# A change to a kernel

A Trainium2 kernel in raw Bass. Each change is traced through the code before it is run; then its result is given, and at the end why.

## The inputs

From the reference program:

~~~python
kernel_name = 'mk_conv_preact_d4_conv_nhwc128_r4_915453'
~~~

The reference program's inputs, by name, type and shape:

~~~text
x: float32 [16, 28, 28, 32]
L0_conv_w_qkv: float32 [32, 96]
L0_conv_b_qkv: float32 [96]
L0_conv_w_proj: float32 [32, 32]
L0_conv_b_proj: float32 [32]
L1_conv_w1: float32 [4, 8, 8]
L1_conv_dw: float32 [3, 3, 1, 32]
L1_conv_in_proj_w: float32 [64, 32]
L1_conv_conv1d_w: float32 [32, 3]
L1_conv_conv1d_b: float32 [32]
L1_conv_x_proj_w: float32 [24, 32]
L1_conv_dt_proj_w: float32 [32, 8]
L1_conv_dt_proj_b: float32 [32]
L1_conv_A_log: float32 [32, 8]
L1_conv_D_param: float32 [32]
L1_conv_out_proj_w: float32 [32, 32]
L1_conv_gamma: float32 [32]
L1_conv_beta: float32 [32]
L1_conv_w2: float32 [4, 8, 8]
L1_conv_wout: float32 [4, 8, 8]
L2_conv_Wa1: float32 [32, 16]
L2_conv_ba1: float32 [16]
L2_conv_Wa2: float32 [32, 16]
L2_conv_ba2: float32 [16]
L2_conv_Wb1: float32 [32, 16]
L2_conv_bb1: float32 [16]
L2_conv_Wb2: float32 [32, 16]
L2_conv_bb2: float32 [16]
L2_conv_ln2_g: float32 [16]
L2_conv_ln2_b: float32 [16]
L2_conv_Wg: float32 [32, 32]
L2_conv_bg: float32 [32]
L2_conv_Wz: float32 [16, 32]
L2_conv_bz: float32 [32]
L3_conv_Wix: float32 [32, 32]
L3_conv_Wim: float32 [32, 32]
L3_conv_Wfx: float32 [32, 32]
L3_conv_Wfm: float32 [32, 32]
L3_conv_Wcx: float32 [32, 32]
L3_conv_Wcm: float32 [32, 32]
L3_conv_Wox: float32 [32, 32]
L3_conv_Wom: float32 [32, 32]
L3_conv_bi: float32 [1, 32]
L3_conv_bf: float32 [1, 32]
L3_conv_bc: float32 [1, 32]
L3_conv_bo: float32 [1, 32]
~~~

## The kernel

This version passes the check below. Parts that the changes do not touch are left out, as marked.

~~~python
import numpy as np
import concourse.bass as bass
from concourse import mybir
from contextlib import ExitStack
F32 = mybir.dt.float32
BF16 = mybir.dt.bfloat16
ALU = mybir.AluOpType
ACT = mybir.ActivationFunctionType
AX = mybir.AxisListType
P = 128
B, H, W, C = 16, 28, 28, 32
G = P // C
J = B // G
T = H * W
N = J * T
SP = 7
LP = T // SP
WS = 7
WT = WS * WS
WP = 64
NH, HD = 4, 8
NW = W // WS
ST = WS * W
NS = N // ST
R, DS = 8, 8
C2 = 16
HT = T // 2
EPS = 1e-5
SCALE = HD ** -0.5
(U_Q, U_K, U_V, U_P, U_A, U_B, U_G, U_X, U_M) = (0, 1, 2, 3, 4, 5, 6, 7, 11)
(U_Z, U_X2, U_WO, U_OUT, U_U, U_CV, U_DL, NU) = (15, 16, 17, 18, 19, 22, 31, 32)
def build(nc, a, out):
    ctx = ExitStack()
    with ctx:
        def sb(name, shape, stack=ctx, dtype=F32):
            return stack.enter_context(nc.sbuf_tensor(name, shape, dtype))
        def sem(name):
            return ctx.enter_context(nc.semaphore(name))
        X = sb("X", [P, N])
        XN = sb("XN", [P, J * 30 * 30])
        BD = sb("BD", [P, NU, P])
        WBC = sb("WBC", [P, 2, 3 * C])
        sel = sb("sel", [3 * C, DS, P], ctx, BF16)
        ident = sb("ident", [P, P])
        bd = sb("bd", [P, G])
        m16 = sb("m16", [P, 16])
        mask8 = sb("mask8", [P, NH])
        m8 = sb("m8", [P, 8])
        maskz = sb("maskz", [P, G])
        WZ = sb("WZ", [P, 2, P])
        VB = sb("VB", [P, P])
        BL = sb("BL", [3, G, C])
        half3 = sb("half3", [3, 1])
        BAB = sb("BAB", [P, 2, C])
        epsc = sb("epsc", [P, 1])
        vec = sb("vec", [P, 16])
        (V_BQ, V_BK, V_BV, V_BP, V_CB, V_DTB, V_D, V_GA, V_BE, V_BG, V_BZ, V_LG, V_BQS, V_BZF, V_BO) = range(15)
        lnb = sb("lnb", [C2, 1])
        Aneg = sb("Aneg", [P, DS])
        W4 = sb("W4", [P, NU, C])
        wzraw = sb("wzraw", [P, C])
        wzs = sb("wzs", [P, C])
# ... lines 63 to 66 left out
        pairs = [ctx.enter_context(nc.psum_tensor(f"pair{i}", [P, 2, 512], F32)) for i in range(4)]
        banks = [pairs[i // 2][:, i % 2, :] for i in range(8)]
        TRB = 5
        setup = ExitStack()
        NB = sb("NB", [P, 18, C], setup)
        TB = sb("TB", [P, 18, C], setup)
        W8 = sb("W8", [P, 3, 8], setup)
        W8X = sb("W8X", [P, C], setup)
        DW = sb("DW", [P, 9], setup)
        C1 = sb("C1", [P, 3], setup)
        AL = sb("AL", [P, DS], setup)
        AE = sb("AE", [P, DS], setup)
        WIN = sb("WIN", [P, 1, C], setup)
# ... lines 80 to 82 left out
        XT = sb("XT", [P, J, G, SP, C], raw)
        XS = sb("XS", [P, J, SP, G, C], raw)
# ... lines 85 to 93 left out
        PT = sb("PT", [P, 2, 2, 2, P], att)
        AO = sb("AO", [P, 2, ST], att)
# ... lines 96 to 101 left out
        NA = 4
        S1 = sb("S1", [P, T + 2], ssm)
        DL = sb("DL", [P, 2, T], ssm)
# ... lines 105 to 108 left out
        NHC = 4
# ... lines 110 to 112 left out
        US = sb("US", [P, J, T], ssm)
        ZS = sb("ZS", [P, J, T], ssm)
        X2 = sb("X2", [P, J, T], ssm)
        YA = sb("YA", [P, 2, T], ssm)
        DU = sb("DU", [P, T], ssm)
# ... lines 118 to 126 left out
        XR = sb("XR", [P, 2, H, J, 32], tri)
# ... lines 128 to 133 left out
        ZT = sb("ZT", [P, 14 * P], tri)
        Gt = sb("Gt", [P, J, T], tri)
        Y = sb("Y", [P, J, T], tri)
# ... lines 137 to 139 left out
        gates = sb("gates", [P, 2, 5, 112], rec)
        hst = sb("hst", [P, 2, 112], rec)
        prods = sb("prods", [P, 2, 112], rec)
# ... lines 143 to 156 left out
        s_hf = sem("s_hf")
# ... lines 158 to 162 left out
        s_xn = sem("s_xn")
        def sems(names):
            return [sem(n) for n in names.split()]
        qk_d, v_r, s_r, t_r, av_r, pj_r, q_r, k_r, exp_r, ring_r = sems("qk_d v_r s_r t_r av_r pj_r q_r k_r exp_r ring_r")
        xw_r, km_r, pn_r, max_r, sub_r, sum_r, rec_r, ao_r, x1_r = sems("xw_r km_r pn_r max_r sub_r sum_r rec_r ao_r x1_r")
        PRODUCTS = "conv x2 u z delta xB xC out var wout".split()
        p_ = {n: sem("p_" + n) for n in PRODUCTS + ["B", "C"]}
        c_ = {n: sem("c_" + n) for n in PRODUCTS}
        a_e, a_u, a_l, a_w, a_da, a_rs = sems("a_e a_u a_l a_w a_da a_rs")
        v_b, v_s, v_c, v_cc, v_dl, v_du, v_y1, v_y2, v_nt1 = sems("v_b v_s v_c v_cc v_dl v_du v_y1 v_y2 v_nt1")
        g_ya, g_ml, g_cw, g_mid, g_low, g_nt0, g_nt2, s1z = sems("g_ya g_ml g_cw g_mid g_low g_nt0 g_nt2 s1z")
        t_pr, t_g, t_z, t_t, t_o, t_sg, t_gd, t_za, t_q, t_r1, t_r2 = sems("t_pr t_g t_z t_t t_o t_sg t_gd t_za t_q t_r1 t_r2")
        t_te, t_xr, t_p1, t_zc, t_c, t_v, t_n, t_y, t_x3, t_pp, t_zz = sems("t_te t_xr t_p1 t_zc t_c t_v t_n t_y t_x3 t_pp t_zz")
        r_z, r_zo, r_t, r_x, r_g, r_go, r_th = sems("r_z r_zo r_t r_x r_g r_go r_th")
        r_in, r_1, r_c, r_h, r_te, r_o = sems("r_in r_1 r_c r_h r_te r_o")
        s_out = [sem("s_out0"), sem("s_out1")]
        block = ctx.enter_context(nc.Block())
        def strip(s):
            return bass.ds(s * ST, ST)
        def windows(ap):
            return ap.rearrange("p (r w c) -> p w r c", r=WS, w=NW)
        def bcast(ap, axis, n):
            ap = ap.unsqueeze(axis)
            shape = list(ap.shape)
            shape[axis] = n
            return ap.broadcast_to(shape)
        def flat(buf):
            return buf[:, :, :].rearrange("p b t -> p (b t)")
        def evac_in(eng, q):
            n, stop = 4 * q, 4 * q + 4
            while n < stop:
                j, s = divmod(n, SP)
                m = min(stop - n, SP - s)
                src = banks[q][:, LP * (n % 4):LP * (n % 4 + m)].rearrange("p (s t) -> p s t", s=m)
                dst = X[:, T * j:T * j + T].rearrange("p (t s) -> p s t", s=SP)[:, s:s + m]
                ins = (eng.activation(dst, src, ACT.Copy) if eng is nc.scalar else eng.tensor_copy(dst, src))
                n += m
            ins.then_inc(s_ev, 1)
        def halves(ap):
            return ap.rearrange("p (h t) -> p h t", h=2)
        PAIR = dict(B=0, C=1, conv=2, u=2, delta=2, xC=2, xB=3, wout=3, out=3, var=3, z=3, x2=3)
        def result(name):
            return pairs[PAIR[name]][:, :, 0:HT]
        FACTORS = (0, 1, 4, 5)
        LAST = (6, 7, 2, 3)
        def take_z(eng, g, columns):
            first = 4 - 4 * (g % 2)
            for b in columns:
                dst = Zc[32 * b:32 * b + H, :, C2 * g:C2 * g + C2].rearrange("p j c -> p c j")
                src = banks[first + b][32 * b:32 * b + H, 0:448].rearrange("p (c j) -> p c j", c=C2)
                ins = eng.activation(dst, src, ACT.Copy) if eng is nc.scalar else eng.tensor_copy(dst, src)
            return ins
        def parts(i):
            return [b if 0 <= b < J else None for b in (i + 2, i + 1, i, i - 1, i - 2)]
        def upper(ap):
            return ap.bitcast(BF16).rearrange("p (t two) -> p t two", two=2)[:, :, 1]
        SSM_STEPS = range(-2, J + 2)
        def rep(dram, off, rows, cols, stride):
            return bass.AP(dram.tensor, off, [[0, G], [stride, rows], [1, cols]])
        loads = {}
        def load(eng, dst, src, stage=1):
            s = s_wp if eng is nc.gpsimd else s_w[stage]
            eng.dma_start(dst, src).then_inc(s, 16)
            loads[s.name] = loads.get(s.name, 0) + 1
        def col(eng, k, name, off=0, stage=1):
            load(eng, vec[:, k:k + 1], bass.AP(a[name].tensor, off, [[0, G], [1, C], [1, 1]]), stage)
        def loaded(eng, stage):
            for s in (s_w[stage], s_wp)[0:2 - min(stage, 1)]:
                eng.wait_ge(s, 16 * loads[s.name])
        @block.sync
        def _(eng):
# ... lines 234 to 257 left out
            def w4(u, name, cols=C, stride=C, c0=0):
                load(eng, W4[:, u, c0:c0 + cols], rep(a[name], 0, C, cols, stride), 2)
# ... lines 260 to 263 left out
            for k, m in enumerate("oifc"):
                w4(U_X + k, f"L3_conv_W{m}x")
                w4(U_M + k, f"L3_conv_W{m}m")
            load(eng, wzraw[:, :], bass.AP(a["L2_conv_Wz"].tensor, 0, [[0, 8], [C, C2], [1, C]]), 2)
            with nc.allow_non_contiguous_dma(reason="small per-channel vectors"):
                col(eng, V_BG, "L2_conv_bg", stage=2)
                col(eng, V_BO, "L3_conv_bo", stage=2)
                load(eng, vec[:, V_LG:V_LG + 1], bass.AP(a["L2_conv_ln2_g"].tensor, 0, [[0, 8], [1, C2], [1, 1]]), 2)
            for k, m in enumerate(("ba1", "ba2", "bb1", "bb2")):
                load(eng, BAB[:, k // 2, C2 * (k % 2):C2 * (k % 2) + C2], bass.AP(a["L2_conv_" + m].tensor, 0, [[0, P], [1, C2]]), 2)
            for k, m in enumerate("ifc"):
                load(eng, BL[k:k + 1, :, :], bass.AP(a["L3_conv_b" + m].tensor, 0, [[0, 1], [0, G], [1, C]]), 2)
            ov = out.rearrange("b h w c -> (b h w c)").rearrange("(r p c) -> p r c", p=112, c=C)
            def store(t, par):
                eng.wait_ge(r_o, t + 1)
                eng.dma_start(ov[:, bass.ds(t * 4, 4), :], Os[:, par]).then_inc(s_out[par], 16)
            with eng.Fori(0, H // 2) as it:
                store(it * 2, 0)
                store(it * 2 + 1, 1)
            for p_ in range(2):
                eng.wait_ge(s_out[p_], 16 * (H // 2))
        @block.gpsimd
        def _(eng):
            eng.memset(NB[:, 16:18, :], 0.0).then_inc(s_z0, 1)
            eng.memset(ident[:, :], 0.0).then_inc(s_mk, 1)
            for m in (bd, m16, m8):
                eng.memset(m[:, :], 1.0).then_inc(s_mk, 1)
            eng.wait_ge(s_mk, 4)
            eng.affine_select(out=ident[:, :], in_=ident[:, :], compare_op=ALU.not_equal, fill=1.0,
                              base=0, pattern=[[-1, P]], channel_multiplier=1).then_inc(s_mk, 1)
            for m, w, n in ((bd, 32, G), (m16, 8, 16), (m8, 16, 8)):
                eng.affine_select(out=m[:, :], in_=m[:, :], compare_op=ALU.is_ge, fill=0.0,
                                  base=0, pattern=[[-w, n]], channel_multiplier=1).then_inc(s_mk, 1)
            eng.memset(half3[:, :], 0.5).then_inc(s_hf, 1)
            eng.wait_ge(s_hf, 1)
            eng.affine_select(out=half3[:, :], in_=half3[:, :], compare_op=ALU.not_equal, fill=1.0,
                              base=-2, pattern=[[0, 1]], channel_multiplier=1).then_inc(s_hf, 1)
            eng.wait_ge(s_mk, 8)
            for m, w, n in ((bd, 32, G), (m16, 8, 16), (m8, 16, 8)):
                eng.affine_select(out=m[:, :], in_=m[:, :], compare_op=ALU.is_ge, fill=0.0,
                                  base=w - 1, pattern=[[w, n]], channel_multiplier=-1).then_inc(s_mk, 1)
            with nc.allow_non_contiguous_dma(reason="small per-channel vectors"):
                for k in range(3):
                    col(eng, V_BQ + k, "L0_conv_b_qkv", C * k, stage=0)
                col(eng, V_BP, "L0_conv_b_proj", stage=0)
            eng.wait_ge(s_ev, 8)
# ... lines 310 to 312 left out
            def pool_att(s, par):
# ... lines 314 to 330 left out
                if cur:
                    for g in range(G):
                        eng.wait_ge(rec_r, 4 * s + g + 1)
                        pg = Pr[:, par, g, :, 0:WT]
                        eng.tensor_tensor(pg, pg, bcast(rc[:, g, :], 2, WT), ALU.mult).then_inc(pn_r, 1)
            for s in (-1, 0, 1, 2):
                pool_att(s, s % 2)
# ... lines 338 to 345 left out
            def pool_ssm(i):
                f, k, c, m, w = parts(i)
                def add(n):
                    if c is None:
                        return
                    eng.wait_ge(v_c, DS * c + n + 1)
                    if n > 1:
                        eng.wait_ge(g_ya, (DS - 1) * c + n - 1)
                    y = YA[:, c % 2, :]
                    eng.tensor_tensor(y, y, hC[:, n % NHC, :], ALU.add).then_inc(g_ya, 1)
                def split(s, name):
                    if k is None:
                        return
                    eng.wait_ge(c_[name], k + 1)
                    two, one = BCf[0:2 * C, k % 2, s, :], BCf[0:C, k % 2, s, :]
                    eng.tensor_tensor(two, two, upper(two), ALU.subtract).then_inc(g_mid, 1)
                    eng.wait_ge(g_mid, 2 * k + s + 1)
                    eng.tensor_tensor(one, one, upper(one), ALU.subtract).then_inc(g_low, 1)
                if w is not None and w < J - 1:
                    eng.wait_ge(v_nt1, w + 1)
# ... lines 366 to 404 left out
        def _(eng):
            chain = [0]
            def link(ins):
                chain[0] += 1
                ins.then_inc(s_a, 1)
                eng.wait_ge(s_a, chain[0])
# ... lines 411 to 416 left out
            def gn(layer):
                eng.wait_ge(s_mv, layer + 1)
                if layer:
                    eng.wait_ge(s_xn, J * layer)
                link(eng.activation(lnv[:, :], mv[:, :, 1], ACT.Ln, bias=epsc[:, 0:1]))
                eng.activation(rstd[:, :], lnv[:, :], ACT.Exp, scale=-0.5).then_inc(s_rs, 1)
            gn(0)
            loaded(eng, 0)
            eng.wait_ge(s_mk2, 2)
            def act_att(s, par):
# ... lines 427 to 431 left out
                if nxt:
# ... lines 433 to 435 left out
                    eng.activation(Qw[:, np_, :, 0:WT].rearrange("p w (r c) -> p w r c", r=WS),
                                   windows(banks[4][:, 0:ST]), ACT.Identity,
                                   bias=vec[:, V_BQS:V_BQS + 1], scale=SCALE).then_inc(q_r, 1)
                    if not fixed or s >= 1:
                        eng.wait_ge(km_r, s)
                    eng.activation(Ks[:, np_].rearrange("p w (r c) -> p w r c", r=WS),
                                   windows(banks[4][:, ST:2 * ST]), ACT.Identity,
                                   bias=vec[:, V_BK:V_BK + 1]).then_inc(k_r, 1)
                for g in range(G):
                    if prv:
# ... lines 446 to 480 left out
            def act_ssm(i):
                f, k, c, m, w = parts(i)
                q = None if k is None else k % 2
                def decays(*states):
                    if c is None:
                        return
                    for n in states:
                        if DS * c + n >= NA:
                            eng.wait_ge(v_s, DS * c + n - NA + 1)
                        eng.activation(dA[:, n % NA, :], DL[:, c % 2, :], ACT.Exp, scale=Aneg[:, n:n + 1]).then_inc(a_da, 1)
                if c is not None:
                    eng.wait_ge(v_dl, c + 1)
                decays(0, 1)
                if k is not None:
# ... lines 495 to 497 left out
                    eng.activation(halves(sp[:, SP_E, :]), result("delta"), ACT.Abs, bias=vec[:, V_DTB:V_DTB + 1])
                    eng.activation(halves(sp[:, SP_M, :]), result("delta"), ACT.Relu, bias=vec[:, V_DTB:V_DTB + 1]).then_inc(c_["delta"], 1)
                    for s, name in enumerate(("xB", "xC")):
                        eng.wait_ge(p_[name], k + 1)
# ... lines 502 to 504 left out
                if k is not None:
                    eng.wait_ge(c_["delta"], k + 1)
                    eng.activation(sp[:, SP_E, :], sp[:, SP_E, :], ACT.Exp, scale=-1.0).then_inc(a_e, 1)
                decays(2, 3)
                if k is not None:
                    eng.wait_ge(a_e, k + 1)
                    eng.activation(sp[:, SP_U, :], sp[:, SP_E, :], ACT.Identity, bias=1.0).then_inc(a_u, 1)
                if m is not None:
                    eng.wait_ge(p_["out"], m + 1)
# ... lines 514 to 522 left out
                if m is not None:
                    eng.wait_ge(p_["var"], m + 1)
                    eng.activation(halves(lv[:, :]), result("var"), ACT.Ln, bias=epsc[:, 0:1]).then_inc(c_["var"], 1)
                if k is not None:
                    eng.wait_ge(a_l, k + 1)
                    eng.activation(sp[:, SP_W, :], sp[:, SP_L, :], ACT.Exp, scale=-1.0).then_inc(a_w, 1)
                if m is not None:
                    eng.wait_ge(c_["var"], m + 1)
                    eng.activation(rs[:, :], lv[:, :], ACT.Exp, scale=-0.5).then_inc(a_rs, 1)
                decays(6, 7)
                if f is not None:
# ... lines 534 to 539 left out
                    eng.wait_ge(p_["u"], f + 1)
                    eng.activation(halves(US[:, f, :]), result("u"), ACT.Silu, bias=vec[:, V_CB:V_CB + 1]).then_inc(c_["u"], 1)
                    eng.wait_ge(p_["z"], f + 1)
                    eng.activation(halves(ZS[:, f, :]), result("z"), ACT.Silu).then_inc(c_["z"], 1)
# ... lines 544 to 550 left out
            for n in range(14):
# ... lines 552 to 555 left out
                if 3 <= n < 11:
                    m = n - 3
                    eng.wait_ge(t_g, m + 1)
                    eng.activation(flat(Gt)[:, m * HT:(m + 1) * HT], banks[2 + m % 2][:, 0:HT], ACT.Sigmoid,
                                   bias=vec[:, V_BG:V_BG + 1]).then_inc(t_gd, 1)
            for g in range(G):
                eng.wait_ge(t_z, g + 1)
# ... lines 563 to 568 left out
            eng.wait_ge(t_v, G)
            eng.activation(zst[:, 2], zst[:, 1], ACT.Ln, bias=epsc[:, 0:1], scale=1.0 / C2).then_inc(t_r1, 1)
            eng.wait_ge(t_r1, 1)
            eng.activation(zst[:, 3], zst[:, 2], ACT.Exp, scale=-0.5).then_inc(t_r2, 1)
            for n in range(4):
                eng.wait_ge(t_t, n + 1)
                m = min(4, 14 - 4 * n) * P
                eng.activation(ZT[:, 512 * n:512 * n + m], banks[4 + n % 2][:, 0:m], ACT.Copy).then_inc(t_te, 1)
            gn(3)
            def act_step(t, par):
                eng.wait_ge(r_z, t + 1)
                if not isinstance(t, int) or t >= 2:
                    eng.wait_ge(r_h, t - 1)
                eng.activation(gates[:, par, 1:4].rearrange("p k n -> p (k n)"), banks[par][:, 0:336], ACT.Tanh).then_inc(r_g, 1)
                eng.wait_ge(r_zo, t + 1)
                eng.activation(gates[:, par, 0, :], banks[6 + par][:, 0:112], ACT.Tanh, bias=vec[:, V_BO:V_BO + 1]).then_inc(r_go, 1)
                eng.wait_ge(r_c, t + 1)
                eng.activation(tcn[:, :], gates[:, 1 - par, 4, :], ACT.Tanh, scale=0.5).then_inc(r_th, 1)
            act_step(0, 0)
            act_step(1, 1)
            with eng.Fori(1, H // 2) as it:
                act_step(it * 2, 0)
                act_step(it * 2 + 1, 1)
        @block.tensor
        def _(eng):
            eng.wait_ge(s_mk, 11)
# ... lines 595 to 603 left out
            def pe_att(s, par):
# ... lines 605 to 628 left out
                if nxt:
# ... lines 630 to 635 left out
                    eng.matmul(banks[4][:, 0:ST], BD[:, U_Q, :], XN[:, strip(s + 1)], start=True, stop=True)
                    eng.matmul(banks[4][:, ST:2 * ST], BD[:, U_K, :], XN[:, strip(s + 1)], start=True, stop=True).then_inc(qk_d, 1)
                def project():
                    eng.wait_ge(ao_r, s - 1)
                    if nxt:
                        eng.wait_ge(k_r, s + 2)
                    elif s > NS:
                        eng.wait_ge(x1_r, NS - 1)
                    eng.matmul(banks[4][:, 0:ST], BD[:, U_P, :], AO[:, par, :], start=True, stop=True).then_inc(pj_r, 1)
                last = fixed and s == NS
                base = 6 * (s - 1) + 4 - (2 if last else 0)
                def transposes(g):
                    eng.wait_ge(pn_r, 4 * (s - 1) + g + 1)
                    if g == 0:
                        eng.wait_ge(ring_r, base if last else base - 2)
                    elif g == 1:
                        eng.wait_ge(ring_r, base)
                    else:
                        eng.wait_ge(ring_r, base + g - 1)
                    bk = banks[5 + (par + 1 + g) % 2]
                    for k in range(4):
# ... lines 657 to 659 left out
                def av(g):
                    eng.wait_ge(ring_r, base + g + 1)
                    if g == 0 and (not fixed or s >= 2):
                        eng.wait_ge(ao_r, s - 1)
                    for w in range(NW):
                        for e in range(2):
                            ins = eng.matmul(banks[7][C * g:C * g + C, WT * w:WT * w + WT], Vst[:, np_, w, g, e, :],
                                             PT[:, g % 2, w // 2, e, 64 * (w % 2):64 * (w % 2) + WT],
                                             start=(e == 0), stop=(e == 1))
                    ins.then_inc(av_r, 1)
# ... lines 670 to 688 left out
                if nxt:
                    eng.wait_ge(xw_r, s + 2)
                    if prv:
                        eng.wait_ge(ring_r, base + 3)
                    for w in range(NW):
                        ins = eng.matmul(banks[5 + (par + 1) % 2][:, P * w:P * w + P], xw[:, np_, w].rearrange("p u k -> p (u k)"),
# ... lines 695 to 707 left out
            def claim(name):
                last = [n for n in order if PAIR[n] == PAIR[name]]
                if last:
                    eng.wait_ge(c_[last[-1]], order.count(last[-1]))
                order.append(name)
            def product(name, w, rhs):
                claim(name)
                for h in range(2):
                    ins = eng.matmul(result(name)[0:w.shape[-1], h, :], w, rhs[:, HT * h:HT * h + HT], start=True, stop=True)
                ins.then_inc(p_[name], 1)
# ... lines 718 to 720 left out
                def spread(name, n):
                    if c is None or n < 0:
                        return
                    s = "BC".index(name)
                    eng.wait_ge(g_low, 2 * c + s + 1)
                    eng.wait_ge((v_b, v_c)[s], DS * c + n)
                    for h in range(2):
                        ins = eng.matmul(result(name)[:, h, :], sel[:, n, :], upper(BCf[:, c % 2, s, HT * h:HT * h + HT]),
                                         start=True, stop=True)
                    ins.then_inc(p_[name], 1)
# ... lines 731 to 743 left out
                def inner(first, last):
                    if f is None:
                        return
                    if first == 0:
                        eng.wait_ge(c_["conv"], f + 1)
                        claim("u")
                    for n in range(first, last):
                        h, tap = divmod(n, 3)
                        ins = eng.matmul(result("u")[:, h, :], BD[:, U_U + tap, :], S1[:, HT * h + tap:HT * h + tap + HT],
                                         start=(tap == 0), stop=(tap == 2))
                    if last == 6:
                        ins.then_inc(p_["u"], 1)
                def slot(n):
                    spread("B", n)
                    spread("C", n - 1)
# ... lines 759 to 803 left out
            for n in range(14):
# ... lines 805 to 815 left out
                if 3 <= n < 11:
# ... lines 817 to 819 left out
                    eng.matmul(banks[2 + m % 2][:, 0:HT].rearrange("p (y x) -> p y x", x=W), BD[:, U_G, :],
                               XR[:, 0, 14 * (m % 2):14 * (m % 2) + 14, m // 2, 0:W], start=True, stop=True).then_inc(t_g, 1)
            eng.wait_ge(t_sg, 14)
            for g in range(G):
# ... lines 824 to 844 left out
            for n in range(8):
                q, par = n % 4, n // 4
                m = min(4, 14 - 4 * q) * P
                eng.wait_ge(t_te, q + 1)
                if n >= 4:
                    eng.wait_ge(t_y, n - 3)
                eng.matmul(banks[LAST[n % 4]][:, 0:m], WZ[:, par, :], ZT[:, 512 * q:512 * q + m],
                           start=True, stop=True).then_inc(t_o, 1)
            def residual(q):
                if q >= 2:
                    eng.wait_ge(r_te, q - 1)
                for k in range(4):
                    ins = eng.transpose(banks[2 + q % 2][0:112, P * k:P * k + P], X[:, 112 * (4 * q + k):112 * (4 * q + k) + 112], ident[:, :])
                ins.then_inc(r_x, 1)
            def biases(t, par):
                if not isinstance(t, int) or t >= 2:
                    eng.wait_ge(r_g, t - 1)
                eng.matmul(banks[par][:, 0:336].rearrange("p (k n) -> p k n", k=3), BL[:, :, :].rearrange("k g c -> k (g c)"),
                           bcast(ident[0:3, 0:3], 2, 112), start=True, stop=False, skip_group_check=True)
            def inputs(t, par):
                if not isinstance(t, int) or t >= 2:
                    biases(t, par)
                zb = banks[par]
                xt = XN[:, 0:N].rearrange("p (b t) -> p b t", b=J)[:, :, bass.ds(t * W, W)]
                if not isinstance(t, int) or t >= 2:
                    eng.wait_ge(r_go, t - 1)
                for k in range(1, 4):
                    eng.matmul(zb[:, 112 * k - 112:112 * k].rearrange("p (b n) -> p b n", b=J), BD[:, U_X + k, :], xt,
                               start=False, stop=False, skip_group_check=True)
                eng.matmul(banks[6 + par][:, 0:112].rearrange("p (b n) -> p b n", b=J), BD[:, U_X, :], xt,
                           start=True, stop=False, skip_group_check=True)
            def recur(t, par):
                zb = banks[par]
                if not isinstance(t, int) or t >= 1:
                    eng.wait_ge(r_h, t)
                else:
                    eng.wait_ge(r_in, 1)
                for k in range(1, 4):
                    ins = eng.matmul(zb[:, 112 * k - 112:112 * k], BD[:, U_M + k, :], hst[:, 1 - par, :], start=False, stop=True,
                                     skip_group_check=True)
                ins.then_inc(r_z, 1)
                eng.matmul(banks[6 + par][:, 0:112], BD[:, U_M, :], hst[:, 1 - par, :], start=False, stop=True,
                           skip_group_check=True).then_inc(r_zo, 1)
            def turn(t, par):
                eng.wait_ge(r_h, t + 1)
                if not isinstance(t, int) or t >= 2:
                    eng.wait_ge(r_o, t - 1)
                eng.transpose(banks[4 + par][0:112, 0:P], hst[:, par, :], ident[:, :]).then_inc(r_t, 1)
            biases(0, 0)
            biases(1, 1)
            eng.wait_ge(s_xn, 4 * J)
            inputs(0, 0)
            recur(0, 0)
            residual(0)
            inputs(1, 1)
            for t in range(1, 7):
                recur(t, t % 2)
                residual(t)
                turn(t - 1, 1 - t % 2)
                inputs(t + 1, 1 - t % 2)
            with eng.Fori(3, H // 2 - 1) as it:
                recur(it * 2 + 1, 1)
                turn(it * 2, 0)
                inputs(it * 2 + 2, 0)
                recur(it * 2 + 2, 0)
                turn(it * 2 + 1, 1)
                inputs(it * 2 + 3, 1)
            recur(H - 1, 1)
            turn(H - 2, 0)
            turn(H - 1, 1)
        @block.vector
        def _(eng):
            chain = [0]
            def link(ins):
                chain[0] += 1
                ins.then_inc(s_v, 1)
                eng.wait_ge(s_v, chain[0])
# ... lines 922 to 928 left out
            def column_stats(j):
                for h in range(2):
                    ins = eng.bn_stats(stats[:, j, h, :], X[:, T * j + HT * h:T * j + HT * h + HT])
                return ins
            def gn_stats(layer, first=0):
                if layer:
                    eng.wait_ge(s_xn, J * layer)
                for j in range(first, J):
                    ins = column_stats(j)
                link(ins)
                for j in range(J):
                    ins = eng.bn_aggr(mv[:, j, :], stats[:, j].rearrange("p h s -> p (h s)"))
                ins.then_inc(s_mv, 1)
                eng.wait_ge(s_mv, layer + 1)
            def gn_apply(layer, dst):
                eng.wait_ge(s_rs, layer + 1)
                for j in range(J):
                    src = X[:, T * j:T * j + T]
                    d = dst(j)
                    if len(d.shape) == 3:
                        src = src.rearrange("p (y x) -> p y x", y=H)
                    eng.tensor_scalar(d, src, mv[:, j, 0:1], rstd[:, j:j + 1], ALU.subtract, ALU.mult).then_inc(s_xn, 1)
            eng.wait_ge(s_ev, 8)
            gn_stats(0)
            eng.wait_ge(s_mk, 11)
            loaded(eng, 0)
            def spread_weights(u0, u1):
                return eng.tensor_tensor(BD[:, u0:u1, :].rearrange("p u (g c) -> p u g c", g=G), bcast(W4[:, u0:u1, :], 2, G),
                                         bcast(bcast(bd[:, :], 1, u1 - u0), 3, C), ALU.mult)
            eng.tensor_scalar(vec[:, V_BQS:V_BQS + 1], vec[:, V_BQ:V_BQ + 1], SCALE, None, ALU.mult)
            eng.tensor_reduce(mask8[:, :], m16[:, :].rearrange("p (g h) -> p h g", g=G), AX.X, ALU.add)
            spread_weights(U_Q, U_P + 1)
            gn_apply(0, lambda j: XN[:, T * j:T * j + T])
            loaded(eng, 1)
            eng.wait_ge(s_hf, 2)
            link(eng.tensor_tensor(maskz[:, :], m8[:, 0:4], m8[:, 4:8], ALU.add))
            for k, dst in ((0, W8X[:, :]), (1, NB[:, 1, :]), (2, NB[:, 2, :])):
                ins = eng.tensor_tensor(dst.rearrange("p (h i) -> p h i", h=4), bcast(W8[:, k, :], 1, 4), bcast(mask8[:, :], 2, 8), ALU.mult)
            link(ins)
            for k in range(3):
                eng.tensor_scalar(NB[:, 4 + k, :], WIN[:, 0, :], C1[:, k:k + 1], None, ALU.mult)
            for k in range(9):
                ins = eng.tensor_scalar(NB[:, 7 + k, :], W8X[:, :], DW[:, k:k + 1], None, ALU.mult)
            link(ins)
            link(eng.transpose(TB[:, :, :].rearrange("p u c -> p (u c)"), NB[:, :, :].rearrange("p u c -> p (u c)")))
            assert chain[0] == TRB
            link(eng.tensor_reduce(omean[:, :], TB[:, 3, :], AX.X, ALU.add))
            link(eng.tensor_scalar(omean[:, :], omean[:, :], 1.0 / C, None, ALU.mult))
            link(eng.tensor_scalar(TB[:, 3, :], TB[:, 3, :], omean[:, 0:1], None, ALU.subtract))
# ... lines 978 to 994 left out
            def dve_att(s, par):
# ... lines 996 to 1000 left out
                if cur:
                    for part in range(2):
# ... lines 1003 to 1007 left out
                        for g in groups:
# ... lines 1009 to 1011 left out
                            eng.tensor_tensor(Ts[:, g, :, :], banks[g][:, 0:392].rearrange("p (m k) -> p m k", k=WT),
                                              bcast(mx[:, g, :], 2, WT), ALU.subtract).then_inc(sub_r, 1)
                if prv2:
                    eng.wait_ge(pj_r, s - 1)
                    xs = X[:, strip(s - 2)]
                    eng.scalar_tensor_tensor(xs, banks[4][:, 0:ST], vec[:, V_BP:V_BP + 1], xs, ALU.add, ALU.add).then_inc(x1_r, 1)
                if cur:
                    for g in range(G):
# ... lines 1020 to 1026 left out
                if prv:
                    eng.wait_ge(av_r, 4 * s)
                    eng.tensor_scalar(windows(AO[:, np_, :]), banks[7][:, 0:ST].rearrange("p (w r c) -> p w r c", w=NW, r=WS),
                                      vec[:, V_BV:V_BV + 1], None, ALU.add).then_inc(ao_r, 1)
            for s in (0, 1, 2):
                dve_att(s, s % 2)
# ... lines 1033 to 1038 left out
                    for j in ((0, 1), (2,))[s - 15]:
                        eng.wait_ge(x1_r, NS // J * (j + 1))
                        column_stats(j)
            eng.wait_ge(x1_r, NS)
            gn_stats(1, first=J - 1)
            eng.wait_ge(s_bd, 1)
            img = XN[:, :].rearrange("p (b y x) -> p b y x", b=J, y=30)
            gn_apply(1, lambda j: img[:, j, 1:29, 1:29])
            loaded(eng, 2)
            eng.tensor_scalar(W4[:, U_X:U_X + 3, :], W4[:, U_X:U_X + 3, :], 0.5, None, ALU.mult)
            eng.tensor_scalar(W4[:, U_M:U_M + 3, :], W4[:, U_M:U_M + 3, :], 0.25, None, ALU.mult)
            eng.tensor_scalar(W4[:, U_M + 3, :], W4[:, U_M + 3, :], 0.5, None, ALU.mult)
            eng.tensor_scalar(vec[:, V_BO:V_BO + 1], vec[:, V_BO:V_BO + 1], 0.5, None, ALU.mult)
            link(eng.tensor_scalar(BL[:, :, :], BL[:, :, :], half3[:, 0:1], None, ALU.mult))
            spread_weights(U_A, U_Z)
            eng.memset(WZ[:, :, :], 0.0)
            link(eng.tensor_scalar(wzs[:, :], wzraw[:, :], vec[:, V_LG:V_LG + 1], None, ALU.mult))
            for par in range(2):
                rows = slice(64 * par, 64 * par + 64)
                eng.tensor_tensor(WZ[rows, par].rearrange("p (g c) -> p g c", g=G), bcast(wzs[rows], 1, G), bcast(maskz[rows], 2, C), ALU.mult)
            def dve_ssm(i):
                f, k, c, m, w = parts(i)
                def times_b(n):
                    eng.wait_ge(p_["B"], DS * c + n + 1)
                    eng.wait_ge(v_du, c + 1)
                    if DS * c + n >= 2:
                        eng.wait_ge(v_s, DS * c + n - 1)
                    eng.tensor_tensor(halves(dBu[:, n % 2, :]), halves(DU[:, :]), result("B"), ALU.mult).then_inc(v_b, 1)
                def scan(n):
                    eng.wait_ge(v_b, DS * c + n + 1)
                    eng.wait_ge(a_da, DS * c + n + 1)
                    if DS * c + n >= 2:
                        eng.wait_ge(v_c, DS * c + n - 1)
                    eng.tensor_tensor_scan(Hs[:, n % 2, :], dA[:, n % NA, :], dBu[:, n % 2, :], 0.0, ALU.mult, ALU.add).then_inc(v_s, 1)
                def times_c(n):
                    eng.wait_ge(p_["C"], DS * c + n + 1)
                    eng.wait_ge(v_s, DS * c + n + 1)
                    if n == 0:
                        dst = YA[:, c % 2, :]
                    else:
                        dst = hC[:, n % NHC, :]
                        before = (DS - 1) * c + n - NHC if n > NHC else (DS - 1) * c + min(n - NHC, 0)
                        if before > 0:
                            eng.wait_ge(g_ya, before)
                    eng.tensor_tensor(halves(dst), halves(Hs[:, n % 2, :]), result("C"), ALU.mult).then_inc(v_c, 1)
                def slot(n):
                    if c is not None:
                        times_b(n)
                        if n:
                            times_c(n - 1)
                        scan(n)
# ... lines 1090 to 1108 left out
                if m is not None:
                    eng.wait_ge(g_ya, (DS - 1) * (m + 1))
                    if m:
                        eng.wait_ge(v_y2, m)
                    eng.scalar_tensor_tensor(y1[:, :], US[:, m, :], vec[:, V_D:V_D + 1], YA[:, m % 2, :], ALU.mult, ALU.add).then_inc(v_y1, 1)
                    eng.wait_ge(v_y1, m + 1)
                    if m:
# ... lines 1116 to 1120 left out
                if k is not None:
                    eng.wait_ge(a_u, k + 1)
                    eng.scalar_tensor_tensor(sp[:, SP_C, :], sp[:, SP_U, :], 1.0, sp[:, SP_E, :], ALU.subtract, ALU.subtract).then_inc(v_cc, 1)
                if w is not None:
                    eng.wait_ge(p_["wout"], w + 1)
# ... lines 1126 to 1131 left out
                if k is not None:
                    eng.wait_ge(g_ml, k + 1)
                    eng.wait_ge(g_cw, k + 1)
                    if k >= 2:
                        eng.wait_ge(a_da, DS * (k - 1))
                    eng.tensor_tensor(DL[:, k % 2, :], sp[:, SP_M, :], sp[:, SP_C, :], ALU.subtract).then_inc(v_dl, 1)
                if k is not None:
                    eng.wait_ge(v_dl, k + 1)
# ... lines 1140 to 1150 left out
            for n in range(14):
# ... lines 1152 to 1154 left out
                eng.tensor_tensor(p1[:, n % 4].rearrange("p (m c) -> p m c", m=16), banks[FACTORS[n % 4]][:, :].rearrange("p (m c) -> p m c", m=16),
                                  bcast(BAB[:, n // 7, :], 1, 16), ALU.add).then_inc(t_p1, 1)
            for s in range(G + 1):
                if s < G:
# ... lines 1159 to 1164 left out
                    link(eng.tensor_reduce(zst[:, 0, g, :], zg, AX.X, ALU.add))
                    eng.scalar_tensor_tensor(zg, bcast(zst[:, 0, g, :], 2, C2), -1.0 / C2, zg, ALU.mult, ALU.add).then_inc(t_c, 1)
                if s:
                    g = s - 1
# ... lines 1169 to 1172 left out
            for q in range(4):
                cols = slice(8 * q, min(8 * q + 8, H))
                zq = Zc[:, cols, :].rearrange("p j (g c) -> p j g c", g=G)
                eng.tensor_tensor(zq, zq, bcast(zst[:, 3, :, cols].rearrange("p g j -> p j g"), 3, C2), ALU.mult).then_inc(t_n, 1)
            eng.wait_ge(t_gd, 8)
            for n in range(8):
# ... lines 1179 to 1184 left out
                Yj, Gj = [m[:, :, :, js].rearrange("p b i j -> p j b i") for m in (Yv, Gv)]
                eng.scalar_tensor_tensor(Yj, src, vec[:, V_BZF:V_BZF + 1], Gj, ALU.add, ALU.mult).then_inc(t_y, 1)
            eng.memset(hst[:, :, :], 0.0)
            eng.memset(gates[:, 0, 4, :], 0.0).then_inc(r_in, 1)
            eng.wait_ge(t_y, 8)
            for j in range(J):
                xs = X[:, T * j:T * j + T]
# ... lines 1192 to 1197 left out
            gn_apply(3, lambda j: XN[:, T * j:T * j + T])
            eng.wait_ge(r_in, 1)
            Rv = Rt[:, :, :].rearrange("p (g m) c -> p m g c", g=G)
            def output(t, par):
                eng.wait_ge(r_t, t + 1)
                if isinstance(t, int) and t < 7:
                    eng.wait_ge(r_te, t + 1)
                if not isinstance(t, int) or t >= 2:
                    eng.wait_ge(s_out[par], (t - par) * 8)
                eng.scalar_tensor_tensor(Os[:, par].rearrange("p g c -> p (g c)"), banks[4 + par][0:112, 0:P], 0.5,
                                         Rt[:, bass.ds(t * 4, 4), :].rearrange("p g c -> p (g c)"), ALU.mult, ALU.add).then_inc(r_o, 1)
            def dve_step(t, par):
                eng.wait_ge(r_g, t + 1)
                eng.scalar_tensor_tensor(prods[:, :, :], gates[:, par, 1:3, :], 1.0, gates[:, par, 3:5, :],
                                         ALU.add, ALU.mult).then_inc(r_1, 1)
                eng.wait_ge(r_1, t + 1)
                eng.scalar_tensor_tensor(gates[:, 1 - par, 4, :], prods[:, 1, :], 0.5, prods[:, 0, :],
                                         ALU.mult, ALU.add).then_inc(r_c, 1)
                if not isinstance(t, int) or t >= 1:
                    output(t - 1, 1 - par)
                eng.wait_ge(r_go, t + 1)
                eng.wait_ge(r_th, t + 1)
                eng.scalar_tensor_tensor(hst[:, par, :], gates[:, par, 0, :], 1.0, tcn[:, :], ALU.add, ALU.mult).then_inc(r_h, 1)
            for t in range(8):
                dve_step(t, t % 2)
                if t < 7:
                    eng.wait_ge(r_x, t + 1)
                    eng.tensor_copy(Rv[:, 4 * t:4 * t + 4], banks[2 + t % 2][0:112, :].rearrange("p (m g c) -> p m g c", m=4, g=G)).then_inc(r_te, 1)
            with eng.Fori(4, H // 2) as it:
                dve_step(it * 2, 0)
                dve_step(it * 2 + 1, 1)
            output(H - 1, 1)
_INS = ['x', 'L0_conv_w_qkv', 'L0_conv_b_qkv', 'L0_conv_w_proj', 'L0_conv_b_proj', 'L1_conv_w1', 'L1_conv_dw',
        'L1_conv_in_proj_w', 'L1_conv_conv1d_w', 'L1_conv_conv1d_b', 'L1_conv_x_proj_w', 'L1_conv_dt_proj_w',
        'L1_conv_dt_proj_b', 'L1_conv_A_log', 'L1_conv_D_param', 'L1_conv_out_proj_w', 'L1_conv_gamma', 'L1_conv_beta',
        'L1_conv_w2', 'L1_conv_wout', 'L2_conv_Wa1', 'L2_conv_ba1', 'L2_conv_Wa2', 'L2_conv_ba2', 'L2_conv_Wb1',
        'L2_conv_bb1', 'L2_conv_Wb2', 'L2_conv_bb2', 'L2_conv_ln2_g', 'L2_conv_ln2_b', 'L2_conv_Wg', 'L2_conv_bg',
        'L2_conv_Wz', 'L2_conv_bz', 'L3_conv_Wix', 'L3_conv_Wim', 'L3_conv_Wfx', 'L3_conv_Wfm', 'L3_conv_Wcx',
        'L3_conv_Wcm', 'L3_conv_Wox', 'L3_conv_Wom', 'L3_conv_bi', 'L3_conv_bf', 'L3_conv_bc', 'L3_conv_bo']
def kernel(**inputs):
# ... lines 1238 to 1241 left out
    for name in _INS:
        v = np.ascontiguousarray(inputs[name])
        arrays[f"in_{name}"] = v
        aps[name] = nc.dram_tensor(f"in_{name}", v.shape, mybir.dt.from_np(v.dtype), kind="ExternalInput").ap()
    out = nc.dram_tensor("out", (B, H, W, C), F32, kind="ExternalOutput").ap()
# ... lines 1247 to 1250 left out
~~~

## The check

Each version is built for the chip and then run in the instruction-level simulator with its race detector on. The run must end, and the outputs must be finite and agree with the reference within bounds. A version can fail by a data race, a semaphore race, a deadlock, NaN or inf, wrong values, a read of memory that it has not written, or a refusal by the build. The simulator fills memory that was never written with NaN and refuses most reads of bytes that still belong to an earlier tile.

## Change 1, to the kernel above

~~~diff
--- before.py
+++ after.py
@@ -49,8 +49,8 @@
         maskz = sb("maskz", [P, G])
         WZ = sb("WZ", [P, 2, P])
         VB = sb("VB", [P, P])
-        BL = sb("BL", [3, G, C])
-        half3 = sb("half3", [3, 1])
+        BL = sb("BL", [3 * C, G, C])
+        pick = sb("pick", [3 * C, 3, 112], ctx, BF16)
         BAB = sb("BAB", [P, 2, C])
         epsc = sb("epsc", [P, 1])
         vec = sb("vec", [P, 16])
@@ -173,8 +173,8 @@
         g_ya, g_ml, g_cw, g_mid, g_low, g_nt0, g_nt2, s1z = sems("g_ya g_ml g_cw g_mid g_low g_nt0 g_nt2 s1z")
         t_pr, t_g, t_z, t_t, t_o, t_sg, t_gd, t_za, t_q, t_r1, t_r2 = sems("t_pr t_g t_z t_t t_o t_sg t_gd t_za t_q t_r1 t_r2")
         t_te, t_xr, t_p1, t_zc, t_c, t_v, t_n, t_y, t_x3, t_pp, t_zz = sems("t_te t_xr t_p1 t_zc t_c t_v t_n t_y t_x3 t_pp t_zz")
-        r_z, r_zo, r_t, r_x, r_g, r_go, r_th = sems("r_z r_zo r_t r_x r_g r_go r_th")
-        r_in, r_1, r_c, r_h, r_te, r_o = sems("r_in r_1 r_c r_h r_te r_o")
+        r_z, r_zc, r_zo, r_t, r_x, r_g, r_gc, r_go, r_th = sems("r_z r_zc r_zo r_t r_x r_g r_gc r_go r_th")
+        r_in, r_1, r_2, r_c, r_h, r_te, r_o = sems("r_in r_1 r_2 r_c r_h r_te r_o")
         s_out = [sem("s_out0"), sem("s_out1")]
         block = ctx.enter_context(nc.Block())
         def strip(s):
@@ -271,8 +271,11 @@
                 load(eng, vec[:, V_LG:V_LG + 1], bass.AP(a["L2_conv_ln2_g"].tensor, 0, [[0, 8], [1, C2], [1, 1]]), 2)
             for k, m in enumerate(("ba1", "ba2", "bb1", "bb2")):
                 load(eng, BAB[:, k // 2, C2 * (k % 2):C2 * (k % 2) + C2], bass.AP(a["L2_conv_" + m].tensor, 0, [[0, P], [1, C2]]), 2)
+            eng.wait_ge(s_hf, 1)
             for k, m in enumerate("ifc"):
-                load(eng, BL[k:k + 1, :, :], bass.AP(a["L3_conv_b" + m].tensor, 0, [[0, 1], [0, G], [1, C]]), 2)
+                for piece in range(3):
+                    row = C * piece + k
+                    load(eng, BL[row:row + 1, :, :], bass.AP(a["L3_conv_b" + m].tensor, 0, [[0, 1], [0, G], [1, C]]), 2)
             ov = out.rearrange("b h w c -> (b h w c)").rearrange("(r p c) -> p r c", p=112, c=C)
             def store(t, par):
                 eng.wait_ge(r_o, t + 1)
@@ -294,10 +297,7 @@
             for m, w, n in ((bd, 32, G), (m16, 8, 16), (m8, 16, 8)):
                 eng.affine_select(out=m[:, :], in_=m[:, :], compare_op=ALU.is_ge, fill=0.0,
                                   base=0, pattern=[[-w, n]], channel_multiplier=1).then_inc(s_mk, 1)
-            eng.memset(half3[:, :], 0.5).then_inc(s_hf, 1)
-            eng.wait_ge(s_hf, 1)
-            eng.affine_select(out=half3[:, :], in_=half3[:, :], compare_op=ALU.not_equal, fill=1.0,
-                              base=-2, pattern=[[0, 1]], channel_multiplier=1).then_inc(s_hf, 1)
+            eng.memset(BL[:, :, :], 0.0).then_inc(s_hf, 1)
             eng.wait_ge(s_mk, 8)
             for m, w, n in ((bd, 32, G), (m16, 8, 16), (m8, 16, 8)):
                 eng.affine_select(out=m[:, :], in_=m[:, :], compare_op=ALU.is_ge, fill=0.0,
@@ -579,9 +579,11 @@
                 eng.wait_ge(r_z, t + 1)
                 if not isinstance(t, int) or t >= 2:
                     eng.wait_ge(r_h, t - 1)
-                eng.activation(gates[:, par, 1:4].rearrange("p k n -> p (k n)"), banks[par][:, 0:336], ACT.Tanh).then_inc(r_g, 1)
+                eng.activation(gates[:, par, 1:3].rearrange("p k n -> p (k n)"), banks[par][:, 0:224], ACT.Tanh, scale=0.5).then_inc(r_g, 1)
+                eng.wait_ge(r_zc, t + 1)
+                eng.activation(gates[:, par, 3, :], banks[2 + par][:, 0:112], ACT.Tanh).then_inc(r_gc, 1)
                 eng.wait_ge(r_zo, t + 1)
-                eng.activation(gates[:, par, 0, :], banks[6 + par][:, 0:112], ACT.Tanh, bias=vec[:, V_BO:V_BO + 1]).then_inc(r_go, 1)
+                eng.activation(gates[:, par, 0, :], banks[6 + par][:, 0:112], ACT.Tanh, bias=vec[:, V_BO:V_BO + 1], scale=0.5).then_inc(r_go, 1)
                 eng.wait_ge(r_c, t + 1)
                 eng.activation(tcn[:, :], gates[:, 1 - par, 4, :], ACT.Tanh, scale=0.5).then_inc(r_th, 1)
             act_step(0, 0)
@@ -852,44 +854,52 @@
                            start=True, stop=True).then_inc(t_o, 1)
             def residual(q):
                 if q >= 2:
-                    eng.wait_ge(r_te, q - 1)
+                    eng.wait_ge(r_o, q - 1)
                 for k in range(4):
-                    ins = eng.transpose(banks[2 + q % 2][0:112, P * k:P * k + P], X[:, 112 * (4 * q + k):112 * (4 * q + k) + 112], ident[:, :])
+                    ins = eng.transpose(banks[4 + q % 2][0:112, P * k:P * k + P], X[:, 112 * (4 * q + k):112 * (4 * q + k) + 112], ident[:, :])
                 ins.then_inc(r_x, 1)
             def biases(t, par):
                 if not isinstance(t, int) or t >= 2:
                     eng.wait_ge(r_g, t - 1)
-                eng.matmul(banks[par][:, 0:336].rearrange("p (k n) -> p k n", k=3), BL[:, :, :].rearrange("k g c -> k (g c)"),
-                           bcast(ident[0:3, 0:3], 2, 112), start=True, stop=False, skip_group_check=True)
+                pieces = upper(BL[:, :, :].rearrange("k g c -> k (g c)"))
+                eng.matmul(banks[par][:, 0:224], pieces, pick[:, 0:2].rearrange("k q n -> k (q n)"),
+                           start=True, stop=False, skip_group_check=True)
+                if not isinstance(t, int) or t >= 2:
+                    eng.wait_ge(r_gc, t - 1)
+                eng.matmul(banks[2 + par][:, 0:112], pieces, pick[:, 2], start=True, stop=False, skip_group_check=True)
             def inputs(t, par):
                 if not isinstance(t, int) or t >= 2:
                     biases(t, par)
-                zb = banks[par]
+                zb = (None, banks[par][:, 0:112], banks[par][:, 112:224], banks[2 + par][:, 0:112])
                 xt = XN[:, 0:N].rearrange("p (b t) -> p b t", b=J)[:, :, bass.ds(t * W, W)]
                 if not isinstance(t, int) or t >= 2:
                     eng.wait_ge(r_go, t - 1)
                 for k in range(1, 4):
-                    eng.matmul(zb[:, 112 * k - 112:112 * k].rearrange("p (b n) -> p b n", b=J), BD[:, U_X + k, :], xt,
+                    eng.matmul(zb[k].rearrange("p (b n) -> p b n", b=J), BD[:, U_X + k, :], xt,
                                start=False, stop=False, skip_group_check=True)
                 eng.matmul(banks[6 + par][:, 0:112].rearrange("p (b n) -> p b n", b=J), BD[:, U_X, :], xt,
                            start=True, stop=False, skip_group_check=True)
             def recur(t, par):
-                zb = banks[par]
+                zb = (None, banks[par][:, 0:112], banks[par][:, 112:224], banks[2 + par][:, 0:112])
                 if not isinstance(t, int) or t >= 1:
                     eng.wait_ge(r_h, t)
                 else:
                     eng.wait_ge(r_in, 1)
-                for k in range(1, 4):
-                    ins = eng.matmul(zb[:, 112 * k - 112:112 * k], BD[:, U_M + k, :], hst[:, 1 - par, :], start=False, stop=True,
-                                     skip_group_check=True)
-                ins.then_inc(r_z, 1)
+                for k in (2, 1, 3):
+                    ins = eng.matmul(zb[k], BD[:, U_M + k, :], hst[:, 1 - par, :], start=False, stop=True, skip_group_check=True)
+                    if k == 1:
+                        ins.then_inc(r_z, 1)
+                ins.then_inc(r_zc, 1)
                 eng.matmul(banks[6 + par][:, 0:112], BD[:, U_M, :], hst[:, 1 - par, :], start=False, stop=True,
                            skip_group_check=True).then_inc(r_zo, 1)
             def turn(t, par):
                 eng.wait_ge(r_h, t + 1)
                 if not isinstance(t, int) or t >= 2:
                     eng.wait_ge(r_o, t - 1)
+                if isinstance(t, int) and t < 7:
+                    eng.wait_ge(r_te, t + 1)
                 eng.transpose(banks[4 + par][0:112, 0:P], hst[:, par, :], ident[:, :]).then_inc(r_t, 1)
+            eng.wait_ge(t_y, 8)
             biases(0, 0)
             biases(1, 1)
             eng.wait_ge(s_xn, 4 * J)
@@ -902,6 +912,7 @@
                 residual(t)
                 turn(t - 1, 1 - t % 2)
                 inputs(t + 1, 1 - t % 2)
+            eng.wait_ge(r_te, 7)
             with eng.Fori(3, H // 2 - 1) as it:
                 recur(it * 2 + 1, 1)
                 turn(it * 2, 0)
@@ -960,7 +971,6 @@
             spread_weights(U_Q, U_P + 1)
             gn_apply(0, lambda j: XN[:, T * j:T * j + T])
             loaded(eng, 1)
-            eng.wait_ge(s_hf, 2)
             link(eng.tensor_tensor(maskz[:, :], m8[:, 0:4], m8[:, 4:8], ALU.add))
             for k, dst in ((0, W8X[:, :]), (1, NB[:, 1, :]), (2, NB[:, 2, :])):
                 ins = eng.tensor_tensor(dst.rearrange("p (h i) -> p h i", h=4), bcast(W8[:, k, :], 1, 4), bcast(mask8[:, :], 2, 8), ALU.mult)
@@ -1045,11 +1055,14 @@
             img = XN[:, :].rearrange("p (b y x) -> p b y x", b=J, y=30)
             gn_apply(1, lambda j: img[:, j, 1:29, 1:29])
             loaded(eng, 2)
-            eng.tensor_scalar(W4[:, U_X:U_X + 3, :], W4[:, U_X:U_X + 3, :], 0.5, None, ALU.mult)
-            eng.tensor_scalar(W4[:, U_M:U_M + 3, :], W4[:, U_M:U_M + 3, :], 0.25, None, ALU.mult)
-            eng.tensor_scalar(W4[:, U_M + 3, :], W4[:, U_M + 3, :], 0.5, None, ALU.mult)
             eng.tensor_scalar(vec[:, V_BO:V_BO + 1], vec[:, V_BO:V_BO + 1], 0.5, None, ALU.mult)
-            link(eng.tensor_scalar(BL[:, :, :], BL[:, :, :], half3[:, 0:1], None, ALU.mult))
+            link(eng.tensor_scalar(W4[:, U_M:U_M + 4, :], W4[:, U_M:U_M + 4, :], 0.5, None, ALU.mult))
+            bl = BL[:, :, :].rearrange("p g c -> p (g c)")
+            link(eng.tensor_tensor(bl[0:2 * C], bl[0:2 * C], upper(bl[0:2 * C]), ALU.subtract))
+            link(eng.tensor_tensor(bl[0:C], bl[0:C], upper(bl[0:C]), ALU.subtract))
+            for q in range(3):
+                rows = slice(C * q, C * q + C)
+                eng.tensor_copy(pick[rows], bcast(ident[rows, C * q:C * q + 3], 2, 112))
             spread_weights(U_A, U_Z)
             eng.memset(WZ[:, :, :], 0.0)
             link(eng.tensor_scalar(wzs[:, :], wzraw[:, :], vec[:, V_LG:V_LG + 1], None, ALU.mult))
@@ -1208,9 +1221,13 @@
                                          Rt[:, bass.ds(t * 4, 4), :].rearrange("p g c -> p (g c)"), ALU.mult, ALU.add).then_inc(r_o, 1)
             def dve_step(t, par):
                 eng.wait_ge(r_g, t + 1)
-                eng.scalar_tensor_tensor(prods[:, :, :], gates[:, par, 1:3, :], 1.0, gates[:, par, 3:5, :],
+                eng.scalar_tensor_tensor(prods[:, 1, :], gates[:, par, 2, :], 1.0, gates[:, par, 4, :],
                                          ALU.add, ALU.mult).then_inc(r_1, 1)
+                eng.wait_ge(r_gc, t + 1)
+                eng.scalar_tensor_tensor(prods[:, 0, :], gates[:, par, 1, :], 1.0, gates[:, par, 3, :],
+                                         ALU.add, ALU.mult).then_inc(r_2, 1)
                 eng.wait_ge(r_1, t + 1)
+                eng.wait_ge(r_2, t + 1)
                 eng.scalar_tensor_tensor(gates[:, 1 - par, 4, :], prods[:, 1, :], 0.5, prods[:, 0, :],
                                          ALU.mult, ALU.add).then_inc(r_c, 1)
                 if not isinstance(t, int) or t >= 1:
@@ -1222,7 +1239,7 @@
                 dve_step(t, t % 2)
                 if t < 7:
                     eng.wait_ge(r_x, t + 1)
-                    eng.tensor_copy(Rv[:, 4 * t:4 * t + 4], banks[2 + t % 2][0:112, :].rearrange("p (m g c) -> p m g c", m=4, g=G)).then_inc(r_te, 1)
+                    eng.tensor_copy(Rv[:, 4 * t:4 * t + 4], banks[4 + t % 2][0:112, :].rearrange("p (m g c) -> p m g c", m=4, g=G)).then_inc(r_te, 1)
             with eng.Fori(4, H // 2) as it:
                 dve_step(it * 2, 0)
                 dve_step(it * 2 + 1, 1)
~~~

### Trace

1. Hunks in order.
- Allocation: `BL` becomes [96, 4, 32] fp32; `half3` goes; new `pick` [96, 3, 112] bf16.
- New semaphores `r_zc`, `r_gc`, `r_2`.
- Sync: waits `s_hf` ≥ 1, then loads each bias into three rows of `BL`.
- GpSimd: `memset(BL)` increments `s_hf`; the `half3` block goes.
- `act_step`: i, f from `banks[par][:, 0:224]`; c from `banks[2 + par]`; `scale=0.5` on i, f, o.
- `residual`: moves to `banks[4 + q % 2]`, waits `r_o`.
- `biases`: two bf16 matmuls, `upper(BL)` by `pick`.
- `inputs`, `recur`: c gate in `banks[2 + par]`; `r_z` after k = 1, `r_zc` after k = 3.
- `turn`: adds an `r_te` wait; new waits `t_y` ≥ 8 and `r_te` ≥ 7.
- Vector: `s_hf` ≥ 2 wait removed; weight scalings changed; `BL` split; `pick` written.
- `dve_step`: `prods` in two ops; the `Rv` copy reads `banks[4 + t % 2]`.

2. Is `BL` written before it is read? GpSimd zeroes all 96 partitions, `s_hf` = 1. Sync waits for 1 and loads rows 0-2, 32-34, 64-66. The vector ops follow `loaded(eng, 2)`, whose count `loads[s.name]` includes the nine loads. The removed `s_hf` ≥ 2 wait guarded only `half3`. Closed.

3. Split values. Rows 0-63 become x − hi(x); rows 0-31 lose their upper half once more; each op is under `link`. Rows 64-95 give hi, 32-63 mid, 0-31 low. `pick[rows]` takes `ident[32q + r, 32q + k]`, 1 at r = k, so gate k sums rows k, 32 + k, 64 + k. Both inputs of each subtract start at partition 0. Both matmul operands are bf16 with K = 96, output fp32. The same stride-2 `upper` view becomes the stationary operand; the Trainium skill page "SBUF — State Buffer" says later dims are element steps along the partition, which a step of 2 is.

4. Scaling. Old: x weights 0.5 for o, i, f; m weights 0.25 for o, i, f, 0.5 for c; biases 0.5, 0.5, 1. New: m weights all 0.5, then `scale=0.5` on i, f, o gives 0.5·x, 0.25·m, 0.5·b. For o, `V_BO` stays halved and is added after the scale. c keeps x·1, m·0.5, b·1. The values agree.

5. `pick` to TensorE. The copies carry no increment, but `eng.wait_ge(t_y, 8)` precedes `biases(0, 0)`, and `t_y` comes from much later vector instructions with `link` waits between. That wait also covers the vector reads of `banks[LAST[...]]` = 6, 7, 2, 3 before the new writes to banks 2 and 3. The lines that read those banks (1179-1184) are left out.

6. Banks 2, 3 in the loop. `biases(t)` waits `r_gc` ≥ t − 1, the ScalarE read of step t − 2, same parity: t = 2 needs 1, t = 27 needs 26. `act_step` reads after `r_zc` ≥ t + 1, set by the last write. `start=True` opens each group in its own bank. In bank `par`, `r_z` rides on k = 1 after k = 2; the Trainium skill page "TensorE: Matmul & The Clock Gate" states that matmuls end in program order. `gates[:, par, 3]` is rewritten at t after `r_h` ≥ t − 1, later than its reader. Sound.

7. Banks 4, 5 now have two writers. TensorE order: `residual(0)` → bank 4; t = 1: `residual(1)` → bank 5, `turn(0, 0)` → bank 4; t = 2: `residual(2)` → bank 4, `turn(1, 1)` → bank 5. Vector order: `dve_step(0)`, copy 0 (bank 4), `dve_step(1)` with `output(0, 0)` (bank 4), copy 1 (bank 5), `dve_step(2)` with `output(1, 1)`.
- `residual(0)`, `residual(1)` follow the ScalarE `ZT` copies out of banks 4, 5 through the `t_te` ≥ q + 1 waits, up to 4.
- `turn(t)` overwrites `residual(t)`: waits `r_te` ≥ t + 1, copy t done. t = 0 needs 1, t = 5 needs 6.
- `residual(q)` overwrites `turn(q - 2)`: waits `r_o` ≥ q − 1, `output(q - 2)` done. q = 2 needs 1, q = 6 needs 5.
- `turn(6)` runs in the loop with a register t, so its own wait is skipped; `eng.wait_ge(r_te, 7)` before `Fori` covers copy 6. `turn(7)` onward waits `r_o` ≥ t − 1.
Every overwrite has its wait.

8. Cycle? `residual(2)` needs `output(0)`, inside `dve_step(1)`, which needs `recur(1)` and `turn(0)`, both issued earlier. `recur(2)` already needed `r_h` ≥ 2, after `output(0)`. `turn(1)` needs copy 1, needing `r_x` ≥ 2, issued at t = 1. `r_te` ≥ 7 needs `dve_step(6)`: `recur(6)`, `turn(5)`, `residual(6)` all precede the wait. `inputs(7)` needs `r_g`, `r_gc`, `r_go` ≥ 6, from `act_step(5)`. No cycle.

9. `prods` write after read. Before, the one write at step t waited `r_g` ≥ t + 1, as the first write still does. `r_g` t + 1 ← `r_z` ← `recur(t)` waits `r_h` ≥ t ← the `hst` op of t − 1 waits `r_th` ≥ t ← `r_c` ≥ t, the reader of `prods`. The second write waits `r_gc`, with the same chain. The combining op waits `r_1` and `r_2`. `gates[:, par, 4]` was written by the `r_c` op, on that chain too. Ordered.

10. New neighbours on VectorE at the scaling block. The `V_BO` scale touches `vec` only. `spread_weights(U_A, U_Z)` reads `W4` after the `link` on the m scale; x weights come straight from DMA under `loaded(eng, 2)`. The second subtract overlaps the first and is linked. In-place `upper(bl)` reads the bytes of the same element that is written. `pick` copies touch disjoint rows at 0, 32, 64.

11. Resources. Three more semaphores on roughly 125. `BL` stays 512 bytes per partition; `pick` adds 672 bytes, and the total cannot be formed with allocations left out. Sync's wait on `s_hf` is met by an early GpSimd memset that waits only on `s_mk` ≥ 4, its own.

12. Weighing. No step found an unordered access, a cycle or a changed value. The riskiest new access is `turn(6, 0)` writing bank 4 while copy 6 reads the residual, closed by `eng.wait_ge(r_te, 7)`; next is `residual(q)` over `turn(q - 2)`, closed by `eng.wait_ge(r_o, q - 1)`. Residual risks are SBUF space and the strided stationary operand. The version is expected to pass.

Verdict before the run: it passes the check (chance of passing: 80 in 100).

### Result

The version passed the check. It also gave the right result on a Trainium2 chip.

## Why change 1 passed

A near version failed with a data race:

~~~text
PsumBankConflict: PSUM bank conflict (core 0): Activation READ(pair0) and the earlier PE WRITE(pair0) both use PSUM bank 0, partitions 0-31, and nothing orders them: the earlier instruction is PE instruction #1811 and engine Activation is only synchronized with PE instructions through #1809.
Prior Instruction I-2699 :  PE Matmult out=[dt.float32@pair0_set+224:[[1024, 128], [1, 112]]] in=[dt.float32@hst_set+112:[[224, 128], [1, 112]], dt.float32@BD_set+1792:[[4096, 128], [1, 128]]] start_tensor_calc=False stop_tensor_calc=True tile_size=(128, 128) tile_position=(0, 0)  update:S[r_zc]++1
[cut]
~~~

From that version to this one (the hunks that bear on the fault; 4 others are left out):

~~~diff
--- before.py
+++ after.py
@@ -577,12 +577,10 @@
             gn(3)
             def act_step(t, par):
+                eng.wait_ge(r_z, t + 1)
                 if not isinstance(t, int) or t >= 2:
                     eng.wait_ge(r_h, t - 1)
-                eng.wait_ge(r_zf, t + 1)
-                eng.activation(gates[:, par, 2, :], banks[par][:, 112:224], ACT.Tanh, scale=0.5).then_inc(r_gf, 1)
-                eng.wait_ge(r_zi, t + 1)
-                eng.activation(gates[:, par, 1, :], banks[par][:, 0:112], ACT.Tanh, scale=0.5).then_inc(r_gi, 1)
+                eng.activation(gates[:, par, 1:3].rearrange("p k n -> p (k n)"), banks[par][:, 0:224], ACT.Tanh, scale=0.5).then_inc(r_g, 1)
                 eng.wait_ge(r_zc, t + 1)
-                eng.activation(gates[:, par, 3, :], banks[par][:, 224:336], ACT.Tanh).then_inc(r_g, 1)
+                eng.activation(gates[:, par, 3, :], banks[2 + par][:, 0:112], ACT.Tanh).then_inc(r_gc, 1)
                 eng.wait_ge(r_zo, t + 1)
                 eng.activation(gates[:, par, 0, :], banks[6 + par][:, 0:112], ACT.Tanh, bias=vec[:, V_BO:V_BO + 1], scale=0.5).then_inc(r_go, 1)
@@ -857,34 +855,40 @@
             def residual(q):
                 if q >= 2:
-                    eng.wait_ge(r_te, q - 1)
+                    eng.wait_ge(r_o, q - 1)
                 for k in range(4):
-                    ins = eng.transpose(banks[2 + q % 2][0:112, P * k:P * k + P], X[:, 112 * (4 * q + k):112 * (4 * q + k) + 112], ident[:, :])
+                    ins = eng.transpose(banks[4 + q % 2][0:112, P * k:P * k + P], X[:, 112 * (4 * q + k):112 * (4 * q + k) + 112], ident[:, :])
                 ins.then_inc(r_x, 1)
             def biases(t, par):
                 if not isinstance(t, int) or t >= 2:
                     eng.wait_ge(r_g, t - 1)
-                eng.matmul(banks[par][:, 0:336], upper(BL[:, :, :].rearrange("k g c -> k (g c)")),
-                           pick[:, :, :].rearrange("k q n -> k (q n)"), start=True, stop=False, skip_group_check=True)
+                pieces = upper(BL[:, :, :].rearrange("k g c -> k (g c)"))
+                eng.matmul(banks[par][:, 0:224], pieces, pick[:, 0:2].rearrange("k q n -> k (q n)"),
+                           start=True, stop=False, skip_group_check=True)
+                if not isinstance(t, int) or t >= 2:
+                    eng.wait_ge(r_gc, t - 1)
+                eng.matmul(banks[2 + par][:, 0:112], pieces, pick[:, 2], start=True, stop=False, skip_group_check=True)
             def inputs(t, par):
                 if not isinstance(t, int) or t >= 2:
                     biases(t, par)
-                zb = banks[par]
+                zb = (None, banks[par][:, 0:112], banks[par][:, 112:224], banks[2 + par][:, 0:112])
                 xt = XN[:, 0:N].rearrange("p (b t) -> p b t", b=J)[:, :, bass.ds(t * W, W)]
                 if not isinstance(t, int) or t >= 2:
                     eng.wait_ge(r_go, t - 1)
                 for k in range(1, 4):
-                    eng.matmul(zb[:, 112 * k - 112:112 * k].rearrange("p (b n) -> p b n", b=J), BD[:, U_X + k, :], xt,
+                    eng.matmul(zb[k].rearrange("p (b n) -> p b n", b=J), BD[:, U_X + k, :], xt,
                                start=False, stop=False, skip_group_check=True)
                 eng.matmul(banks[6 + par][:, 0:112].rearrange("p (b n) -> p b n", b=J), BD[:, U_X, :], xt,
                            start=True, stop=False, skip_group_check=True)
             def recur(t, par):
-                zb = banks[par]
+                zb = (None, banks[par][:, 0:112], banks[par][:, 112:224], banks[2 + par][:, 0:112])
                 if not isinstance(t, int) or t >= 1:
                     eng.wait_ge(r_h, t)
                 else:
                     eng.wait_ge(r_in, 1)
-                for k, done in ((2, r_zf), (1, r_zi), (3, r_zc)):
-                    eng.matmul(zb[:, 112 * k - 112:112 * k], BD[:, U_M + k, :], hst[:, 1 - par, :], start=False, stop=True,
-                               skip_group_check=True).then_inc(done, 1)
+                for k in (2, 1, 3):
+                    ins = eng.matmul(zb[k], BD[:, U_M + k, :], hst[:, 1 - par, :], start=False, stop=True, skip_group_check=True)
+                    if k == 1:
+                        ins.then_inc(r_z, 1)
+                ins.then_inc(r_zc, 1)
                 eng.matmul(banks[6 + par][:, 0:112], BD[:, U_M, :], hst[:, 1 - par, :], start=False, stop=True,
                            skip_group_check=True).then_inc(r_zo, 1)
@@ -893,5 +897,8 @@
                 if not isinstance(t, int) or t >= 2:
                     eng.wait_ge(r_o, t - 1)
+                if isinstance(t, int) and t < 7:
+                    eng.wait_ge(r_te, t + 1)
                 eng.transpose(banks[4 + par][0:112, 0:P], hst[:, par, :], ident[:, :]).then_inc(r_t, 1)
+            eng.wait_ge(t_y, 8)
             biases(0, 0)
             biases(1, 1)
~~~

The weak point is ScalarE reading a PSUM bank that TensorE is still writing. The Trainium skill page "PSUM — Partial Sum Buffer" gives the rule: two engines on one bank and quadrant collide even at disjoint columns, so the guard goes by bank.

The near version kept i, f and c in `banks[par]`, with one semaphore per gate. The message names the matmul that updates `r_zc` (`pair0_set+224`, the c columns of bank 0) as #1811, with ScalarE synchronized only through #1809. By the order `(2, r_zf), (1, r_zi), (3, r_zc)`, two instructions back is likely the f matmul. The reader is then likely the activation on `banks[par][:, 112:224]` after `eng.wait_ge(r_zf, t + 1)`.

This version gives c its own bank, `banks[2 + par][:, 0:112]`, read after `eng.wait_ge(r_zc, t + 1)`. `if k == 1: ins.then_inc(r_z, 1)` puts the increment on the last write to `banks[par]`, so the read of `banks[par][:, 0:224]` follows every write of that step. In the first kernel `ins.then_inc(r_z, 1)` after the whole loop did the same job.

The move displaced the residual into banks 4 and 5. There `eng.wait_ge(r_o, q - 1)`, `eng.wait_ge(r_te, t + 1)` and, before `Fori`, `eng.wait_ge(r_te, 7)` order the sharing; no run of this layout without them is shown.

The trace in hindsight. The forecast was right. Step 6 decided it: it placed `r_z` on k = 1, the last write to `banks[par]`, and the c read behind `r_zc`, though it never stated the per-bank collision rule. Step 7 closed the sharing of banks 4 and 5. Step 5 rested on left-out vector lines for the reads of banks 2 and 3, and step 11 on an estimated semaphore count and an unformed SBUF total. The build and the chip run settle SBUF space, the semaphore count and the stride-2 stationary operand `pieces`.

To carry over. When one activation over several PSUM gate columns is split so that ScalarE can start earlier, check that each read waits for the last matmul into its whole bank, not only into its columns. If a gate moves to another bank, trace every earlier user of that bank and of any bank it displaces.
